# A change to a kernel

A Trainium2 kernel in raw Bass. Each change is traced through the code before it is run; then its result is given, and at the end why.

## The inputs

From the reference program:

~~~python
kernel_name = 'mk_conv_preact_d4_conv_nhwc64_r2_331e58'
~~~

The reference program's inputs, by name, type and shape:

~~~text
x: float32 [8, 128, 128, 32]
L0_conv_w1: float32 [32, 4]
L0_conv_wg: float32 [4, 32, 32]
L0_conv_w2: float32 [32, 4]
L1_conv_kernel: float32 [4, 4]
L2_conv_W_qk: float32 [288, 32]
L2_conv_b_qk: float32 [288]
L2_conv_temperature: float32 [4]
L3_conv_W1: float32 [32, 9]
L3_conv_b1: float32 [9]
L3_conv_gamma: float32 [32]
L3_conv_beta: float32 [32]
~~~

## The kernel

This version passes the check below.

~~~python
import numpy as np
import concourse.bass as bass
from concourse import mybir
from contextlib import ExitStack
P = 128
B, H, W, C = 8, 128, 128, 32
G = P // C
NS = B // G
PIX = W * H
MULTI = 4
HEADS, WS = 4, 8
CK = C // HEADS
NWIN = W // WS
N = WS * WS
TAPS = 4
PW, PH = 16, 8
OW = PW - TAPS + 1
OH = PH + TAPS - 1
STRIPS = -(-W // OW)
LAST_W = W - OW * (STRIPS - 1)
QUARTERS, QP = 4, 4
QH = QP * PH
COLS = 96
K9 = 9
BANK = 512
CHUNK = 4 * BANK
RING = 2
DEEP = 4
ROWS = 8
GN_EPS, BN_EPS, LEAKY = 1e-5, 1e-3, 0.3
FIELDS = [
    ("ident", P), ("wg", MULTI * G * C), ("w2", MULTI), ("fir", OW * OH), ("wk", P), ("temp", P), ("bk", P),
    ("wq", HEADS * N), ("bq", N), ("bkc", 1), ("tempc", 1), ("w9", COLS), ("b9", G * K9),
    ("shift", 3 * P), ("mean8", P), ("w1", MULTI), ("gamma", 1), ("beta", 1), ("gn_eps", 1), ("bn_eps", 1),
    ("root", 1), ("minus", 1),
]
AT, _n = {}, 0
for _name, _size in FIELDS:
    AT[_name] = (_n, _size)
    _n += _size
NCONST = _n
def build(nc, x, consts, choose, out):
    fp32 = mybir.dt.float32
    ALU = mybir.AluOpType
    ACT = mybir.ActivationFunctionType
    ds = bass.ds
    ctx = ExitStack()
    with ctx:
        def sb(name, cols):
            return ctx.enter_context(nc.sbuf_tensor(name, [P, cols], fp32))
        def sem(name):
            return ctx.enter_context(nc.semaphore(name))
        X = sb("X", NS * PIX)
        cst = sb("cst", NCONST)
        ST = sb("ST", NS * 4 * H)
        MW = NWIN * NWIN * (C + 1)
        work = sb("work", MW + 7168)
        stats = sb("stats", 64 * 6)
        mv = sb("mv", 2)
        co = sb("co", 16)
        l0s = sb("l0s", 2 * MULTI)
        warm = sb("warm", 2)
        ksum = sb("ksum", NWIN * NWIN)
        vall = sb("vall", 4 * NS)
        bns = sb("bns", 16)
        ps = ctx.enter_context(nc.psum_tensor("ps", [P, 8, BANK], fp32))
        X3 = X[:, :].rearrange("p (w h) -> p w h", h=H)
        X5 = X[:, :].rearrange("p (b w h) -> p b w h", w=W // 4, h=H)
        X4 = X[:, :].rearrange("p (j w h) -> p j w h", w=NWIN, h=H)
        def c(name, rows=slice(0, P)):
            a, n = AT[name]
            return cst[rows, a:a + n]
        ident = c("ident")
        wg = c("wg").rearrange("p (m n) -> p m n", m=MULTI)
        wq = c("wq").rearrange("p (h n) -> p h n", h=HEADS)
        shift = c("shift").rearrange("p (k n) -> p k n", k=3)
        rstd, nmr, minus_mean = co[:, 0:1], co[:, 1:2], co[:, 2:3]
        ve = co[:, 3:4]
        def columns(s, w):
            return X5[:, ds(s * 4, 4), ds(w, 1), :].rearrange("p b o h -> p (b o) h")
        def rows4(v):
            return v.rearrange("p (b h) -> p b h", b=4)
        def part(at, shape):
            n = int(np.prod(shape))
            v = work[:, at:at + n]
            names = "abcdef"[:len(shape)]
            pat = "p (" + " ".join(names) + ") -> p " + " ".join(names)
            return v.rearrange(pat, **{k: s for k, s in zip(names[1:], shape[1:])}), at + n
        LOADS, LW = 4, 8
        stage, _e = part(0, [LOADS, G, LW * C])
        lined, _ = part(_e, [RING, LW, G, C])
        yb, _e = part(0, [DEEP, CHUNK])
        zb, _e = part(_e, [RING, CHUNK])
        acc, _ = part(_e, [CHUNK])
        strip, _e = part(0, [RING, H, PW])
        patch, _ = part(_e, [DEEP, QP, P])
        mall, _e0 = part(0, [NWIN, NWIN, C + 1])
        xn, _e = part(_e0, [RING, NWIN, WS, WS])
        xw, _e = part(_e, [RING, 4, P])
        kh, _e = part(_e, [RING, 4, G, P])
        mh, _e = part(_e0, [RING, NWIN, G, C])
        rs, _e = part(_e, [RING, 4, P])
        qb, _ = part(_e, [RING, NWIN // 2, WS, WS])
        T, _e = part(0, [W + 2, G * K9])
        xc, _e = part(_e, [DEEP, BANK])
        s_rows, _e = part(_e, [W * G])
        sel, _e = part(_e, [W // 4, P])
        vb, _ = part(_e, [DEEP, BANK])
        row, _o = part(0, [ROWS, BANK])
        assert _o <= (W + 2) * G * K9 and LOADS * G * LW * C <= (W + 2) * G * K9 + DEEP * BANK
        ob, _ = part(_e, [RING, G, 4, 4, C])
        ring_sems = {}
        def rsem(name, owner, ring=RING):
            s = sem(name)
            ring_sems.setdefault(owner, []).append((s, ring))
            return s
        def after(n, ring=RING):
            return n + 1 + ring
        def slot(n):
            return n + 1
        s_const = sem("consts_loaded")
        s_ident = sem("ident_loaded")
        s_warm = sem("warm_set")
        s_stage = sem("stage_ended")
        s_passed = sem("wait_passed")
        s_load = [sem(f"chunk_loaded{u}") for u in range(LOADS)]
        s_lined = sem("chunk_lined_up")
        s_in = sem("bank_transposed")
        s_inst = sem("bank_measured")
        s_bank = sem("bank_copied")
        s_aggr = sem("moments_ready")
        s_pool = sem("pool_step")
        s_y = sem("y_ready")
        s_zp = sem("z_projected")
        s_zs = rsem("z_ready", "act")
        s_x1 = rsem("z_added", "dve")
        s_strip = sem("strip_ready")
        s_zero = sem("buffers_zeroed")
        s_zero0 = sem("first_buffer_zeroed")
        s_pt = sem("patches_transposed")
        s_pc = rsem("patches_copied", "act", DEEP)
        s_cv = rsem("pair_filtered", "pe", 2 * DEEP)
        s_x2 = rsem("pair_added", "dve", 2 * RING)
        s_xn = sem("windows_normalised")
        s_wt = sem("windows_projected")
        s_xw = rsem("xw_ready", "act")
        s_kh = rsem("kh_ready", "dve")
        s_m = rsem("m_summed", "pe")
        s_mc = rsem("m_copied", "act")
        s_sp = sem("sums_projected")
        s_qb = sem("query_bias_ready")
        s_xb = rsem("query_bias_added", "dve")
        s_mh = sem("mh_ready")
        s_r = sem("r_summed")
        s_rc = rsem("r_copied", "act")
        s_xt = rsem("r_transposed", "pe")
        s_x3 = rsem("x3_written", "dve")
        s_xc = sem("x3n_ready")
        s_tp = rsem("t_projected", "pe", DEEP)
        s_td = rsem("t_stored", "dve", DEEP)
        s_sm = sem("s_summed")
        s_ss = sem("s_stored")
        s_sel = sem("sel_loaded")
        s_sc = sem("s_spread")
        s_v = rsem("v_ready", "dve", DEEP)
        s_g = sem("bn_step")
        s_fc = sem("out_s_spread")
        s_fv = rsem("out_v_ready", "dve", DEEP)
        s_fy = sem("out_y_ready")
        s_fl = sem("out_l_ready")
        s_fo = sem("out_sum_ready")
        s_ft = rsem("out_transposed", "pe", ROWS)
        s_fe = rsem("out_chunk_ready", "act", DEEP)
        s_out = [sem(f"chunk_stored{u}") for u in range(RING)]
        STAGES = 9
        UNITS = PIX // CHUNK * MULTI
        ENG = 5
        def alone(eng):
            eng.sem_inc(s_passed, 1)
        def stage_end(eng, s, k):
            eng.drain().then_inc(s_stage, 1)
            eng.wait_ge(s_stage, s * (STAGES * ENG) + (k + 1) * ENG)
            alone(eng)
        def start_rings(eng, owner):
            for s, ring in ring_sems.get(owner, []):
                eng.sem_inc(s, ring)
        def spread_s(s, n, bank):
            return nc.tensor.matmul(ps[:, bank, :], sel[:, n, :], ST[:, ds(s * (4 * H), 4 * H)], start=True, stop=True)
        block = ctx.enter_context(nc.Block())
        @block.sync
        def _(sp):
            def load(s, n, u):
                sp.dma_start(stage[:, u, :, :],
                             x[s * G:s * G + G, :, ds(n * LW, LW), :].rearrange("g h w c -> h g (w c)")
                             ).then_inc(s_load[u], 16)
            sp.dma_start(ident, consts[:, 0:P]).then_inc(s_ident, 16)
            for u in range(LOADS):
                load(0, u, u)
            sp.dma_start(cst[:, P:NCONST], consts[:, P:NCONST]).then_inc(s_const, 16)
            for s in range(NS):
                with sp.Fori(1, W // LW // LOADS) as i:
                    for u in range(LOADS):
                        sp.wait_ge(s_lined, i * 4 + (s * 16 + u - 3))
                        alone(sp)
                        load(s, i * LOADS + u, u)
                for k in range(STAGES):
                    if k == 5:
                        sp.dma_start(sel[:, :, :], choose[:, :, :]).then_inc(s_sel, 16)
                    if k == 7 and s + 1 < NS:
                        for u in range(LOADS):
                            load(s + 1, u, u)
                    sp.drain().then_inc(s_stage, 1)
                    sp.wait_ge(s_stage, s * (STAGES * ENG) + (k + 1) * ENG)
            with sp.Fori(0, NS) as s:
                with sp.Fori(0, 4) as i:
                    for u in range(RING):
                        sp.wait_ge(s_fe, after(s * 32 + i * 8 + (4 * u + 3), DEEP))
                        for g in range(G):
                            o = out.rearrange("i h (b w) c -> h i b (w c)", b=4)
                            o = o[:, ds(s * G + g, 1), :, ds(i * (8 * C) + 4 * C * u, 4 * C)].rearrange("h a b w -> h (a b) w")
                            sp.dma_start(o, ob[:, u, g, :, :, :].rearrange("p b w c -> p b (w c)")).then_inc(s_out[u], 16)
            for u in range(RING):
                sp.wait_ge(s_out[u], NS * 4 * 64 + 64)
        @block.tensor
        def _(pe):
            start_rings(pe, "pe")
            pe.sem_inc(s_in, 2 * RING)
            pe.sem_inc(s_r, 2 * RING)
            pe.wait_ge(s_ident, 16)
            with pe.Fori(0, NS) as s:
                with pe.Fori(0, W // LW // LOADS) as i:
                    for u in range(LOADS):
                        pe.wait_ge(s_lined, s * 16 + i * 4 + (u + 1))
                        for b in range(2):
                            pe.wait_ge(s_bank, s * 32 + i * 8 + (2 * u + b + 1))
                            for w in range(4):
                                last = pe.transpose(ps[:, 2 * u + b, w * H:(w + 1) * H],
                                                    lined[:, u % 2, 4 * b + w, :, :].rearrange("p g c -> p (g c)"), ident)
                            last.then_inc(s_in, 1)
                stage_end(pe, s, 0)
                with pe.Fori(0, PIX // CHUNK) as i:
                    for m in range(MULTI):
                        k = s * UNITS + i * MULTI + m
                        pe.wait_ge(s_y, k + 1)
                        pe.wait_ge(s_zs, slot(k))
                        for b in range(4):
                            last = pe.matmul(ps[:, 4 * (m % 2) + b, :], wg[:, m, :], yb[:, m, b * BANK:(b + 1) * BANK],
                                             start=True, stop=True)
                        last.then_inc(s_zp, 1)
                stage_end(pe, s, 1)
                def to_patches(t, u, q):
                    nn = (s * STRIPS + t) * QUARTERS + q
                    if q == 0:
                        pe.wait_ge(s_strip, s * STRIPS + t + 1)
                    pe.wait_ge(s_pc, slot(nn))
                    for k in range(QP):
                        rows = strip[:, u, q * QH + k * PH:q * QH + (k + 1) * PH, :]
                        last = pe.transpose(ps[:, q, k * P:k * P + P], rows.rearrange("p h w -> p (h w)"), ident)
                    last.then_inc(s_pt, 1)
                def filtered(t, q):
                    nn = (s * STRIPS + t) * QUARTERS + q
                    pe.wait_ge(s_pc, after(nn, DEEP))
                    for par in range(2):
                        pe.wait_ge(s_x2, slot(nn * 2 + par))
                        for k in range(par, QP, 2):
                            last = pe.matmul(ps[:, DEEP + 2 * (q % 2) + par, k // 2 * (OW * OH):(k // 2 + 1) * (OW * OH)],
                                             patch[:, q, k, :], c("fir"), start=True, stop=True)
                        last.then_inc(s_cv, 1)
                def two_strips(t, last=False):
                    for u in range(2):
                        for q in range(QUARTERS):
                            t1, q1 = u + (q + 1) // QUARTERS, (q + 1) % QUARTERS
                            if not (last and t1 == 2):
                                to_patches(t + t1, t1 % 2, q1)
                            filtered(t + u, q)
                to_patches(0, 0, 0)
                with pe.Fori(0, STRIPS // 2 - 1) as i:
                    two_strips(i * 2)
                two_strips(STRIPS - 2, last=True)
                stage_end(pe, s, 2)
                def project(w1, n, xu, hf):
                    nn = s * 32 + n
                    if hf == 0:
                        pe.wait_ge(s_xn, s * 16 + w1 + 1)
                    pe.wait_ge(s_xw, slot(nn))
                    pe.wait_ge(s_kh, slot(nn))
                    for what, bank in ((ident, 0), (c("wk"), 2)):
                        for pp in range(4):
                            h1 = 2 * (4 * hf + pp)
                            px = xn[:, xu, h1:h1 + 2, :, :].rearrange("p h j i -> p (h j i)")
                            o = ps[:, bank + hf, pp * P:pp * P + P]
                            if bank == 0:
                                pe.transpose(o, px, what)
                            else:
                                last = pe.matmul(o, px, what, start=True, stop=True)
                    last.then_inc(s_wt, 1)
                def m_sum(n, u):
                    nn = s * 32 + n
                    pe.wait_ge(s_xw, after(nn))
                    pe.wait_ge(s_kh, after(nn))
                    pe.wait_ge(s_mc, slot(nn))
                    for pp in range(4):
                        for g in range(G):
                            last = pe.matmul(ps[C * g:C * g + C, 4 + u, pp * P:pp * P + P],
                                             xw[:, u, pp, C * g:C * g + C], kh[:, u, pp, g, :],
                                             start=True, stop=True)
                    last.then_inc(s_m, 1)
                project(0, 0, 0, 0)
                project(0, 1, 0, 1)
                m_sum(0, 0)
                with pe.Fori(0, 7) as i:
                    for u in range(2):
                        w1 = i * 2 + (u + 1)
                        project(w1, w1 * 2, 1 - u, 0)
                        m_sum(w1 * 2 - 1, 1)
                        project(w1, w1 * 2 + 1, 1 - u, 1)
                        m_sum(w1 * 2, 0)
                project(15, 30, 1, 0)
                m_sum(29, 1)
                project(15, 31, 1, 1)
                m_sum(30, 0)
                m_sum(31, 1)
                pe.wait_ge(s_mc, after(s * 32 + 31))
                pe.matmul(ps[:, 6, 0:NWIN * NWIN], c("wk"), mall[:, :, :, C:C + 1].rearrange("p a b o -> p (a b o)"),
                          start=True, stop=True).then_inc(s_sp, 1)
                stage_end(pe, s, 3)
                def r_sum(w1, n, mu, hf):
                    nn = s * 32 + n
                    if hf == 0:
                        pe.wait_ge(s_mh, s * 16 + w1 + 1)
                    pe.wait_ge(s_rc, slot(nn))
                    for hp in range(2):
                        for hd in range(HEADS):
                            mvg = mh[:, mu, 8 * hf + hp:8 * hf + hp + 7:2, :, hd * CK:hd * CK + CK]
                            o = ps[N * hp:N * hp + N, hf, :].rearrange("p (q g d) -> p q g d", q=4, g=G)
                            last = pe.matmul(o[:, :, :, hd * CK:hd * CK + CK], wq[:, hd, :], mvg,
                                             start=(hd == 0), stop=(hd == HEADS - 1))
                    last.then_inc(s_r, 1)
                def r_back(n, u):
                    nn = s * 32 + n
                    pe.wait_ge(s_rc, after(nn))
                    pe.wait_ge(s_x3, slot(nn))
                    for q in range(4):
                        last = pe.transpose(ps[:, 2 + u, q * P:q * P + P], rs[:, u, q, :], ident)
                    last.then_inc(s_xt, 1)
                r_sum(0, 0, 0, 0)
                r_sum(0, 1, 0, 1)
                r_back(0, 0)
                with pe.Fori(0, 7) as i:
                    for u in range(2):
                        w1 = i * 2 + (u + 1)
                        r_sum(w1, w1 * 2, 1 - u, 0)
                        r_back(w1 * 2 - 1, 1)
                        r_sum(w1, w1 * 2 + 1, 1 - u, 1)
                        r_back(w1 * 2, 0)
                r_sum(15, 30, 1, 0)
                r_back(29, 1)
                r_sum(15, 31, 1, 1)
                r_back(30, 0)
                r_back(31, 1)
                stage_end(pe, s, 4)
                with pe.Fori(0, 8) as i:
                    for u in range(DEEP):
                        nn = s * 32 + i * DEEP + u
                        pe.wait_ge(s_xc, nn + 1)
                        pe.wait_ge(s_td, slot(nn))
                        for w in range(4):
                            last = pe.matmul(ps[:, u, w * COLS:w * COLS + COLS], xc[:, u, w * H:w * H + H], c("w9"),
                                             start=True, stop=True)
                        last.then_inc(s_tp, 1)
                stage_end(pe, s, 5)
                for k in range(K9):
                    ki, kj = divmod(k, 3)
                    mvg = T[:, 2 - kj:2 - kj + W, :].rearrange("p w (g k) -> p w g k", k=K9)[:, :, :, k]
                    last = pe.matmul(ps[:, 7, :], shift[:, ki, :], mvg, start=(k == 0), stop=(k == K9 - 1))
                last.then_inc(s_sm, 1)
                pe.wait_ge(s_ss, s + 1)
                for b in range(4):
                    last = pe.transpose(ps[:, 6, b * H:b * H + H], s_rows[:, b * P:b * P + P], ident)
                last.then_inc(s_sm, 1)
                stage_end(pe, s, 6)
                pe.wait_ge(s_sel, s * 16 + 16)
                for n in range(32):
                    pe.wait_ge(s_v, slot(s * 32 + n))
                    spread_s(s, n, n % DEEP).then_inc(s_sc, 1)
                stage_end(pe, s, 7)
                stage_end(pe, s, 8)
            pe.wait_ge(s_g, 2)
            pe.matmul(ps[:, DEEP, 0:NS], c("mean8"), bns[:, 0:2], start=True, stop=True).then_inc(s_g, 1)
            pe.wait_ge(s_g, 7)
            pe.matmul(ps[:, DEEP + 1, 0:NS], c("mean8"), bns[:, 4:6], start=True, stop=True).then_inc(s_g, 1)
            with pe.Fori(0, NS) as s:
                def out_s(n):
                    pe.wait_ge(s_fv, slot(s * 32 + n))
                    spread_s(s, n, n % DEEP).then_inc(s_fc, 1)
                def out_t(n):
                    nn = s * 32 + n
                    pe.wait_ge(s_fo, nn + 1)
                    pe.wait_ge(s_fe, slot(nn))
                    for w in range(4):
                        last = pe.transpose(ps[:, DEEP + n % DEEP, w * P:w * P + P], row[:, n % ROWS, w * H:w * H + H],
                                            ident)
                    last.then_inc(s_ft, 1)
                for n in range(DEEP + 1):
                    out_s(n)
                for n in range(32):
                    if n + DEEP + 1 < 32:
                        out_s(n + DEEP + 1)
                    out_t(n)
        @block.scalar
        def _(act):
            start_rings(act, "act")
            act.sem_inc(s_bank, 8)
            act.wait_ge(s_warm, 1)
            act.sem_inc(s_out[0], 64)
            act.sem_inc(s_out[1], 64)
            with act.Fori(0, NS) as s:
                with act.Fori(0, 4) as i:
                    for b in range(8):
                        act.wait_ge(s_inst, s * 32 + i * 8 + b + 1)
                        act.activation(X[:, ds(s * PIX + i * 8 * BANK + b * BANK, BANK)], ps[:, b, :], ACT.Copy
                                       ).then_inc(s_bank, 1)
                act.activation(warm[:, 1:2], warm[:, 0:1], ACT.Gelu)
                stage_end(act, s, 0)
                def gelu_y(i, m):
                    act.activation(yb[:, m, :], X[:, ds(s * PIX + i * CHUNK, CHUNK)], ACT.Gelu,
                                   scale=l0s[:, m:m + 1], bias=l0s[:, MULTI + m:MULTI + m + 1]).then_inc(s_y, 1)
                def gelu_z(i, m):
                    k = s * UNITS + i * MULTI + m
                    act.wait_ge(s_zp, k + 1)
                    act.wait_ge(s_x1, slot(k))
                    act.activation(zb[:, m % 2, :], ps[:, 4 * (m % 2):4 * (m % 2) + 4, :].rearrange("p a b -> p (a b)"),
                                   ACT.Gelu).then_inc(s_zs, 1)
                gelu_y(0, 0)
                gelu_y(0, 1)
                with act.Fori(0, PIX // CHUNK - 1) as i:
                    for m in range(MULTI):
                        gelu_y(i + (m + 2) // MULTI, (m + 2) % MULTI)
                        gelu_z(i, m)
                for m in range(MULTI):
                    if m + 2 < MULTI:
                        gelu_y(PIX // CHUNK - 1, m + 2)
                    gelu_z(PIX // CHUNK - 1, m)
                stage_end(act, s, 1)
                with act.Fori(0, STRIPS) as t:
                    for q in range(QUARTERS):
                        nn = (s * STRIPS + t) * QUARTERS + q
                        act.wait_ge(s_pt, nn + 1)
                        act.wait_ge(s_cv, slot(nn * 2 + 1))
                        act.activation(patch[:, q, :, :].rearrange("p a b -> p (a b)"), ps[:, q, :], ACT.Copy
                                       ).then_inc(s_pc, 1)
                stage_end(act, s, 2)
                def copy_xw(n, u):
                    nn = s * 32 + n
                    act.wait_ge(s_wt, nn + 1)
                    act.wait_ge(s_m, slot(nn))
                    act.activation(xw[:, u, :, :].rearrange("p a b -> p (a b)"), ps[:, u, :], ACT.Copy
                                   ).then_inc(s_xw, 1)
                def copy_m(n, u):
                    nn = s * 32 + n
                    act.wait_ge(s_m, after(nn))
                    src = ps[:, 4 + u, :].rearrange("p (a b) -> p a b", b=N)[:, :, 0:C + 1]
                    dst = work[:, ds(n * (8 * (C + 1)), 8 * (C + 1))].rearrange("p (a b) -> p a b", b=C + 1)
                    act.activation(dst, src, ACT.Copy).then_inc(s_mc, 1)
                copy_xw(0, 0)
                with act.Fori(0, 15) as i:
                    for u in range(2):
                        copy_xw(i * 2 + (u + 1), 1 - u)
                        copy_m(i * 2 + u, u)
                copy_xw(31, 1)
                copy_m(30, 0)
                copy_m(31, 1)
                stage_end(act, s, 3)
                def spread_m(w1, u):
                    act.wait_ge(s_r, s * 32 + w1 * 2 + 2)
                    for g in range(G):
                        src = work[C * g:C * g + C, ds(w1 * (NWIN * (C + 1)), NWIN * (C + 1))
                                   ].rearrange("p (a b) -> p a b", b=C + 1)[:, :, 0:C]
                        last = act.activation(mh[C * g:C * g + C, u, :, g, :], src, ACT.Copy)
                    last.then_inc(s_mh, 1)
                def copy_r(n, u):
                    nn = s * 32 + n
                    act.wait_ge(s_r, after(nn) + RING)
                    act.wait_ge(s_xt, slot(nn))
                    act.activation(rs[:, u, :, :].rearrange("p a b -> p (a b)"), ps[:, u, :], ACT.Copy
                                   ).then_inc(s_rc, 1)
                act.wait_ge(s_zero0, s + 1)
                spread_m(0, 0)
                act.wait_ge(s_zero, s * 2 + 2)
                with act.Fori(0, 7) as i:
                    for u in range(2):
                        w1 = i * 2 + u
                        spread_m(w1 + 1, 1 - u)
                        copy_r(w1 * 2, 0)
                        copy_r(w1 * 2 + 1, 1)
                spread_m(15, 1)
                for n in range(28, 32):
                    copy_r(n, n % 2)
                stage_end(act, s, 4)
                with act.Fori(0, 8) as i:
                    for u in range(DEEP):
                        nn = s * 32 + i * DEEP + u
                        act.wait_ge(s_tp, slot(nn))
                        act.activation(xc[:, u, :], X[:, ds(s * PIX + i * (DEEP * BANK) + u * BANK, BANK)], ACT.Identity,
                                       scale=rstd, bias=nmr).then_inc(s_xc, 1)
                for k in range(5, STAGES):
                    stage_end(act, s, k)
            for s in range(NS):
                def norm(n, u):
                    act.wait_ge(s_fv, after(s * 32 + n, DEEP))
                    act.activation(row[:, u, :], row[:, u, :], ACT.Identity, scale=bns[:, 12 + s:13 + s],
                                   bias=bns[:, 15:16]).then_inc(s_fy, 1)
                def lay(n, j, k, i):
                    act.wait_ge(s_ft, after(s * 32 + n, ROWS))
                    if j == 0:
                        act.wait_ge(s_out[k], s * 256 + i * 64 + 64)
                    o = ob[:, k, :, :, j, :].rearrange("p g b c -> p b g c")
                    act.activation(o, ps[:, DEEP + j, :].rearrange("p (b g c) -> p b g c", b=4, g=G), ACT.Copy
                                   ).then_inc(s_fe, 1)
                LEAD = 4
                for n in range(LEAD):
                    norm(n, n)
                with act.Fori(0, 3) as i:
                    for j in range(8):
                        norm(i * 8 + (j + LEAD), (j + LEAD) % ROWS)
                        lay(i * 8 + j, j % 4, j // 4, i)
                for j in range(8):
                    if j + LEAD < 8:
                        norm(24 + j + LEAD, j + LEAD)
                    lay(24 + j, j % 4, j // 4, 3)
        @block.vector
        def _(dve):
            start_rings(dve, "dve")
            with dve.Fori(0, NS) as s:
                def measure(i, u):
                    for b in range(2 * u, 2 * u + 2):
                        dve.wait_ge(s_in, after(s * 32 + i * 8 + b) + RING)
                        dve.bn_stats(stats[:, ds(i * 48 + 6 * b, 6)], ps[:, b, :]).then_inc(s_inst, 1)
                def moments(n):
                    dve.drain()
                    dve.bn_aggr(mv[:, :], stats[:, 0:6 * n]).then_inc(s_aggr, 1)
                with dve.Fori(0, 4) as i:
                    for u in range(LOADS):
                        dve.wait_ge(s_load[u], s * 64 + i * 16 + 16)
                        dve.wait_ge(s_in, s * 32 + i * 8 + (2 * u + 2))
                        dve.tensor_copy(lined[:, u % 2, :, :, :],
                                        stage[:, u, :, :].rearrange("p g (w c) -> p w g c", c=C)).then_inc(s_lined, 1)
                        if u:
                            measure(i, u - 1)
                    measure(i, LOADS - 1)
                moments(32)
                stage_end(dve, s, 0)
                with dve.Fori(0, PIX // CHUNK) as i:
                    x_in = X[:, ds(s * PIX + i * CHUNK, CHUNK)]
                    for m in range(MULTI):
                        k = s * UNITS + i * MULTI + m
                        dve.wait_ge(s_zs, after(k))
                        dve.wait_ge(s_x1, slot(k) + 1)
                        dve.scalar_tensor_tensor(acc if m < MULTI - 1 else x_in, zb[:, m % 2, :],
                                                 c("w2")[:, m:m + 1], acc if m else x_in, ALU.mult, ALU.add
                                                 ).then_inc(s_x1, 1)
                    dve.wait_ge(s_x1, after(k))
                    alone(dve)
                    for b in range(4):
                        dve.bn_stats(stats[:, ds(i * 24 + 6 * b, 6)], X[:, ds(s * PIX + i * CHUNK + b * BANK, BANK)])
                moments(32)
                stage_end(dve, s, 1)
                def norm_strip(t, u, lo, hi):
                    dve.tensor_scalar(strip[:, u, :, lo:hi].rearrange("p h w -> p w h"),
                                      X3[:, ds(s * W + t * OW + (lo - 1), hi - lo), :], rstd, nmr,
                                      ALU.mult, ALU.add).then_inc(s_strip, 1)
                def add_quarter(t, q, ow):
                    nn = ((s * STRIPS + t) * QUARTERS + q) * 2
                    for par in range(2):
                        dve.wait_ge(s_cv, after(nn + par, 2 * DEEP))
                        dve.wait_ge(s_x2, after(nn + par - 1, 2 * RING))
                        src = ps[:, DEEP + 2 * (q % 2) + par, 0:2 * OW * OH].rearrange("p (k w h) -> p w k h", k=2, h=OH)
                        top = q * QH + par * PH - 2
                        parts = ((0, 2),)
                        if top < 0 or top + 2 * PH + OH > H:
                            parts = ((0, 1), (1, 2))
                        for a, b in parts:
                            h0 = top + a * 2 * PH
                            if b - a == 2:
                                v = X3[:, ds(s * W + t * OW, ow), h0:h0 + 4 * PH]
                                v = v.rearrange("p w (k h) -> p w k h", k=2)[:, :, :, 0:OH]
                                add = src[:, 0:ow]
                            else:
                                lo, n = max(0, -h0), min(OH, H - h0)
                                v = X3[:, ds(s * W + t * OW, ow), h0 + lo:h0 + n]
                                add = src[:, 0:ow, a, lo:n]
                            last = dve.tensor_tensor(v, v, add, ALU.add)
                        last.then_inc(s_x2, 1)
                def measure_quarter(t, q, ow):
                    nn = ((s * STRIPS + t) * QUARTERS + q) * 2
                    dve.wait_ge(s_x2, after(nn + (2 if q < QUARTERS - 1 else 1), 2 * RING))
                    alone(dve)
                    dve.bn_stats(stats[:, ds(t * (6 * QUARTERS) + 6 * q, 6)],
                                 X3[:, ds(s * W + t * OW, ow), q * QH:(q + 1) * QH])
                def add_strip(t, ow, nxt=None):
                    dve.wait_ge(s_strip, s * STRIPS + t + (2 if ow == OW else 1))
                    add_quarter(t, 0, ow)
                    for q in range(1, QUARTERS):
                        add_quarter(t, q, ow)
                        measure_quarter(t, q - 1, ow)
                    if nxt:
                        if nxt[3] < PW:
                            dve.memset(strip[:, 1, :, nxt[3]:PW], 0.0)
                        norm_strip(*nxt)
                    measure_quarter(t, QUARTERS - 1, ow)
                dve.memset(strip[:, 0, :, 0:1], 0.0)
                norm_strip(0, 0, 1, PW)
                norm_strip(1, 1, 0, PW)
                with dve.Fori(0, STRIPS // 2 - 2) as i:
                    for u in range(2):
                        add_strip(i * 2 + u, OW, (i * 2 + (u + 2), u, 0, PW))
                add_strip(STRIPS - 4, OW, (STRIPS - 2, 0, 0, PW))
                add_strip(STRIPS - 3, OW, (STRIPS - 1, 1, 0, LAST_W + 1))
                add_strip(STRIPS - 2, OW)
                add_strip(STRIPS - 1, LAST_W)
                moments(STRIPS * QUARTERS)
                stage_end(dve, s, 2)
                def norm_windows(w1, u):
                    dve.tensor_scalar(xn[:, u, :, :, :].rearrange("p h j i -> p j i h"),
                                      X4[:, ds(s * 8, 8), ds(w1, 1), :].rearrange("p j a (i h) -> p (j a) i h", i=WS),
                                      rstd, nmr, ALU.mult, ALU.add).then_inc(s_xn, 1)
                def keys(n, u):
                    nn = s * 32 + n
                    dve.wait_ge(s_wt, nn + 1)
                    dve.wait_ge(s_m, slot(nn))
                    for hp in range(2):
                        rows = slice(N * hp, N * hp + N)
                        k_in = ps[rows, 2 + u, :].rearrange("p (a g d) -> p a g d", a=4, g=G)
                        bias = c("bk", rows).rearrange("p (o g d) -> p o g d", o=1, g=G).broadcast_to([N, 4, G, C])
                        o = kh[rows, u, :, :, N * hp:N * hp + C]
                        last = dve.tensor_tensor(o, k_in, bias, ALU.add)
                    last.then_inc(s_kh, 1)
                dve.wait_ge(s_zero, s * 2 + 1)
                norm_windows(0, 0)
                norm_windows(1, 1)
                with dve.Fori(0, 7) as i:
                    for u in range(2):
                        w1 = i * 2 + u
                        keys(w1 * 2, 0)
                        keys(w1 * 2 + 1, 1)
                        norm_windows(w1 + 2, u)
                for n in range(28, 32):
                    keys(n, n % 2)
                dve.wait_ge(s_sp, s + 1)
                dve.scalar_tensor_tensor(ksum[:, :], c("bkc").broadcast_to([P, NWIN * NWIN]), float(N),
                                         ps[:, 6, 0:NWIN * NWIN], ALU.mult, ALU.add)
                stage_end(dve, s, 3)
                dve.memset(mh[:, 0, :, :, :], 0.0).then_inc(s_zero0, 1)
                with dve.Fori(0, 16) as i:
                    def half_windows(hf):
                        return X3[:, ds(s * W + i * WS, WS), 64 * hf:64 * hf + 64]
                    def measure_x3(hf):
                        dve.wait_ge(s_x3, after(s * 32 + i * 2 + hf))
                        alone(dve)
                        dve.bn_stats(stats[:, ds(i * 12 + 6 * hf, 6)], half_windows(hf))
                    def windows(hf):
                        return half_windows(hf).rearrange("p j (q i) -> p j q i", i=WS)
                    for hf in range(2):
                        dve.wait_ge(s_qb, s * 32 + i * 2 + (hf + 1))
                        dve.tensor_tensor(windows(hf), windows(hf), qb[:, hf, :, :, :].rearrange("p q j i -> p j q i"),
                                          ALU.add).then_inc(s_xb, 1)
                    for hf in range(2):
                        nn = s * 32 + i * 2 + hf
                        dve.wait_ge(s_xt, after(nn))
                        dve.wait_ge(s_xb, after(nn))
                        src = ps[:, 2 + hf, :].rearrange("p (q j i) -> p j q i", j=WS, i=WS)
                        dve.tensor_tensor(windows(hf), windows(hf), src, ALU.add).then_inc(s_x3, 1)
                    measure_x3(0)
                    measure_x3(1)
                moments(32)
                stage_end(dve, s, 4)
                with dve.Fori(0, 8) as i:
                    for u in range(DEEP):
                        nn = s * 32 + i * DEEP + u
                        dve.wait_ge(s_tp, after(nn, DEEP))
                        o = T[:, ds(i * (4 * DEEP) + 4 * u + 1, 4), :]
                        bias = c("b9").rearrange("p (o n) -> p o n", o=1).broadcast_to([P, 4, G * K9])
                        src = ps[:, u, 0:4 * COLS].rearrange("p (w n) -> p w n", n=COLS)[:, :, 0:G * K9]
                        dve.tensor_tensor(o, src, bias, ALU.add).then_inc(s_td, 1)
                dve.drain()
                dve.memset(T[:, 0:2, :], 0.0)
                dve.memset(T[:, W:W + 2, :], 0.0)
                stage_end(dve, s, 5)
                dve.wait_ge(s_sm, s * 2 + 1)
                dve.tensor_copy(s_rows[:, :], ps[:, 7, :]).then_inc(s_ss, 1)
                dve.wait_ge(s_sm, s * 2 + 2)
                dve.tensor_copy(ST[:, ds(s * (4 * H), 4 * H)], ps[:, 6, :])
                stage_end(dve, s, 6)
                with dve.Fori(0, 8) as i:
                    def measure_v(u):
                        dve.wait_ge(s_v, after(s * 32 + i * DEEP + u, DEEP))
                        alone(dve)
                        dve.bn_stats(stats[:, ds(i * (6 * DEEP) + 6 * u, 6)], vb[:, u, :])
                    for u in range(DEEP):
                        dve.wait_ge(s_sc, s * 32 + i * DEEP + (u + 1))
                        dve.scalar_tensor_tensor(rows4(vb[:, u, :]), columns(s, i * DEEP + u), minus_mean,
                                                 rows4(ps[:, u, :]), ALU.add, ALU.mult).then_inc(s_v, 1)
                        if u:
                            measure_v(u - 1)
                    measure_v(DEEP - 1)
                moments(32)
                stage_end(dve, s, 7)
                dve.tensor_copy(vall[:, ds(s * 4, 2)], mv[:, :])
                dve.tensor_copy(vall[:, ds(s * 4 + 2, 1)], rstd)
                dve.tensor_copy(vall[:, ds(s * 4 + 3, 1)], minus_mean)
                stage_end(dve, s, 8)
            dve.wait_ge(s_g, 3)
            va = vall[:, :].rearrange("p (s k) -> p k s", k=4)
            steps = [3]
            def step(ins):
                ins.then_inc(s_g, 1)
                steps[0] += 1
                dve.wait_ge(s_g, steps[0])
            step(dve.tensor_reduce(bns[:, 8:9], ps[:, DEEP, 0:NS], mybir.AxisListType.X, ALU.add))
            step(dve.tensor_scalar(bns[:, 4:6], bns[:, 0:2], bns[:, 8:9], None, ALU.subtract))
            step(dve.tensor_tensor(bns[:, 4:6], bns[:, 4:6], bns[:, 4:6], ALU.mult))
            dve.tensor_tensor(bns[:, 4:6], bns[:, 4:6], bns[:, 2:4], ALU.add).then_inc(s_g, 1)
            dve.wait_ge(s_g, 8)
            steps[0] = 8
            step(dve.tensor_reduce(bns[:, 9:10], ps[:, DEEP + 1, 0:NS], mybir.AxisListType.X, ALU.add))
            dve.wait_ge(s_g, 11)
            steps[0] = 11
            step(dve.tensor_tensor(bns[:, 11:12], bns[:, 10:11], c("gamma"), ALU.mult))
            step(dve.tensor_tensor(bns[:, 12:14], va[:, 2, :], bns[:, 11:12].broadcast_to([P, 2]), ALU.mult))
            step(dve.tensor_tensor(bns[:, 14:15], bns[:, 8:9], bns[:, 11:12], ALU.mult))
            step(dve.tensor_tensor(bns[:, 15:16], c("beta"), bns[:, 14:15], ALU.subtract))
            for s in range(NS):
                def scaled(n, u):
                    dve.wait_ge(s_fc, n + (s * 32 + 1))
                    dve.wait_ge(s_ft, slot(n + s * 32))
                    dve.scalar_tensor_tensor(rows4(row[:, u, :]), columns(s, n), vall[:, 4 * s + 3:4 * s + 4],
                                             rows4(ps[:, u % DEEP, :]), ALU.add, ALU.mult).then_inc(s_fv, 1)
                def leaky(n, u):
                    dve.wait_ge(s_fy, n + (s * 32 + 1))
                    dve.scalar_tensor_tensor(row[:, u, :], row[:, u, :], LEAKY, row[:, u, :], ALU.mult, ALU.max
                                             ).then_inc(s_fl, 1)
                scaled(0, 0)
                scaled(1, 1)
                with dve.Fori(0, 32 // ROWS - 1) as i:
                    for u in range(ROWS):
                        scaled(i * ROWS + (u + 2), (u + 2) % ROWS)
                        leaky(i * ROWS + u, u)
                for n in range(32 - ROWS, 32):
                    if n + 2 < 32:
                        scaled(n + 2, (n + 2) % ROWS)
                    leaky(n, n % ROWS)
        @block.gpsimd
        def _(pool):
            pool.memset(warm[:, :], 0.0).then_inc(s_warm, 1)
            pool.wait_ge(s_const, 16)
            pool.tensor_tensor(c("wk"), c("wk"), c("temp"), ALU.mult)
            pool.tensor_tensor(c("bk"), c("bk"), c("temp"), ALU.mult)
            pool.tensor_tensor(c("bkc"), c("bkc"), c("tempc"), ALU.mult)
            PS = 18
            with pool.Fori(0, NS) as s:
                cnt = [0]
                def step(ins):
                    cnt[0] += 1
                    ins.then_inc(s_pool, 1)
                    pool.wait_ge(s_pool, s * PS + cnt[0])
                    alone(pool)
                def coefficients(k):
                    pool.wait_ge(s_aggr, s * 5 + k + 1)
                    step(pool.tensor_tensor(ve, mv[:, 1:2], c("gn_eps"), ALU.add))
                    step(pool.tensor_tensor(rstd, ve, c("root"), ALU.pow))
                    step(pool.tensor_tensor(minus_mean, mv[:, 0:1], c("minus"), ALU.mult))
                    step(pool.tensor_tensor(nmr, minus_mean, rstd, ALU.mult))
                coefficients(0)
                step(pool.tensor_tensor(l0s[:, 0:MULTI], c("w1"), rstd.broadcast_to([P, MULTI]), ALU.mult))
                step(pool.tensor_tensor(l0s[:, MULTI:2 * MULTI], c("w1"), nmr.broadcast_to([P, MULTI]), ALU.mult))
                stage_end(pool, s, 0)
                coefficients(1)
                stage_end(pool, s, 1)
                pool.memset(kh[:, :, :, :, :], 0.0)
                pool.drain()
                for hp in range(2):
                    last = pool.memset(kh[N * hp:N * hp + N, :, :, :, N * hp + C:N * hp + C + 1], 1.0)
                last.then_inc(s_zero, 1)
                pool.drain()
                coefficients(2)
                stage_end(pool, s, 2)
                stage_end(pool, s, 3)
                pool.memset(mh[:, 1, :, :, :], 0.0).then_inc(s_zero, 1)
                with pool.Fori(0, NWIN) as w1:
                    for hf in range(2):
                        half = NWIN // 2
                        pool.wait_ge(s_xb, slot(s * 32 + w1 * 2 + hf))
                        pool.tensor_tensor(
                            qb[:, hf, :, :, :].rearrange("p q j i -> p q (j i)"),
                            c("bq").rearrange("p (o n) -> p o n", o=1).broadcast_to([P, half, N]),
                            ksum[:, ds(w1 * NWIN + hf * half, half)].rearrange("p (q o) -> p q o", o=1
                                                                               ).broadcast_to([P, half, N]),
                            ALU.mult).then_inc(s_qb, 1)
                coefficients(3)
                assert cnt[0] == PS
                stage_end(pool, s, 4)
                stage_end(pool, s, 5)
                stage_end(pool, s, 6)
                stage_end(pool, s, 7)
                stage_end(pool, s, 8)
            va = vall[:, :].rearrange("p (s k) -> p k s", k=4)
            pool.tensor_tensor(bns[:, 0:2], va[:, 0, :], va[:, 2, :], ALU.mult).then_inc(s_g, 1)
            pool.tensor_tensor(bns[:, 2:4], va[:, 1, :], va[:, 2, :], ALU.mult)
            pool.drain()
            pool.tensor_tensor(bns[:, 2:4], bns[:, 2:4], va[:, 2, :], ALU.mult).then_inc(s_g, 1)
            pool.wait_ge(s_g, 9)
            pool.tensor_tensor(bns[:, 10:11], bns[:, 9:10], c("bn_eps"), ALU.add).then_inc(s_g, 1)
            pool.wait_ge(s_g, 10)
            pool.tensor_tensor(bns[:, 10:11], bns[:, 10:11], c("root"), ALU.pow).then_inc(s_g, 1)
            with pool.Fori(0, NS) as s:
                with pool.Fori(0, 32 // ROWS) as i:
                    for u in range(ROWS):
                        n = i * ROWS + u
                        pool.wait_ge(s_fl, s * 32 + i * ROWS + (u + 1))
                        pool.tensor_tensor(rows4(row[:, u, :]), columns(s, n), rows4(row[:, u, :]), ALU.add
                                           ).then_inc(s_fo, 1)
def constants(w1, wg, w2, fir, W_qk, b_qk, temperature, W9, b9, gamma, beta):
    t = np.zeros((P, NCONST), np.float32)
    def put(name, a):
        at, n = AT[name]
        t[:, at:at + n] = np.asarray(a, np.float32).reshape(P, n)
    put("ident", np.eye(P))
    a = np.zeros((G, C, MULTI, G, C), np.float32)
    for j in range(G):
        a[j, :, :, j] = wg.transpose(2, 0, 1)
    put("wg", a)
    put("w2", np.tile(w2, (G, 1)))
    a = np.zeros((PH, PW, OW, OH), np.float32)
    for h in range(PH):
        for w in range(PW):
            for j in range(max(0, w - TAPS + 1), min(OW, w + 1)):
                a[h, w, j, h:h + TAPS] = fir[::-1, w - j]
    put("fir", a)
    a = np.zeros((G, C, G, C), np.float32)
    for g in range(G):
        a[g, :, g] = W_qk[N * HEADS:].T
    put("wk", a)
    heads = np.repeat(temperature, CK)
    put("temp", np.broadcast_to(np.tile(heads, G), (P, P)))
    put("bk", np.broadcast_to(np.tile(b_qk[N * HEADS:], G), (P, P)))
    put("bkc", np.tile(b_qk[N * HEADS:], G))
    put("tempc", np.tile(heads, G))
    q = W_qk[:N * HEADS].reshape(HEADS, WS, WS, C).transpose(3, 0, 2, 1)
    put("wq", np.broadcast_to(q[None], (G, C, HEADS, WS, WS)))
    bq = b_qk[:N * HEADS].reshape(HEADS, WS, WS).transpose(0, 2, 1).reshape(HEADS, N)
    put("bq", np.tile(np.repeat(bq, CK, axis=0), (G, 1)))
    a = np.zeros((G, C, COLS), np.float32)
    for g in range(G):
        a[g, :, g * K9:(g + 1) * K9] = W9
    put("w9", a)
    put("b9", np.broadcast_to(np.tile(b9, G), (P, G * K9)))
    a = np.zeros((P, 3, P), np.float32)
    for k in range(3):
        for h in range(1, H - 1):
            a[h, k, h + k - 1] = 1
    put("shift", a)
    put("mean8", np.tile(np.eye(C), (G, G)) / B)
    put("w1", np.tile(w1, (G, 1)))
    put("gamma", np.tile(gamma, G))
    put("beta", np.tile(beta, G))
    for name, v in (("gn_eps", GN_EPS), ("bn_eps", BN_EPS), ("root", -0.5), ("minus", -1.0)):
        put(name, np.full(P, v))
    return t
def kernel(x, L0_conv_w1, L0_conv_wg, L0_conv_w2, L1_conv_kernel, L2_conv_W_qk, L2_conv_b_qk, L2_conv_temperature,
           L3_conv_W1, L3_conv_b1, L3_conv_gamma, L3_conv_beta):
    import concourse.bacc as bacc
    from concourse.bass_utils import run_bass_kernel_spmd
    weights = [np.asarray(a) for a in (
        L0_conv_w1, L0_conv_wg, L0_conv_w2, L1_conv_kernel, L2_conv_W_qk, L2_conv_b_qk, L2_conv_temperature,
        L3_conv_W1, L3_conv_b1, L3_conv_gamma, L3_conv_beta)]
    choose = np.zeros((W // 4, G, W // 4, G, C), np.float32)
    for w in range(W // 4):
        for g in range(G):
            choose[w, g, w, g] = 1
    arrays = {"x": np.ascontiguousarray(x), "consts": constants(*weights), "choose": choose.reshape(P, W // 4, P)}
    nc = bacc.Bacc("TRN2", target_bir_lowering=False, num_devices=1)
    ins = [nc.dram_tensor(k, a.shape, mybir.dt.float32, kind="ExternalInput").ap() for k, a in arrays.items()]
    out = nc.dram_tensor("out", (B, H, W, C), mybir.dt.float32, kind="ExternalOutput").ap()
    build(nc, *ins, out)
    return run_bass_kernel_spmd(nc, [arrays], core_ids=[0]).results[0]["out"]
~~~

## The check

Each version is built for the chip and then run in the instruction-level simulator with its race detector on. The run must end, and the outputs must be finite and agree with the reference within bounds. A version can fail by a data race, a semaphore race, a deadlock, NaN or inf, wrong values, a read of memory that it has not written, or a refusal by the build. The simulator fills memory that was never written with NaN and refuses most reads of bytes that still belong to an earlier tile. The race detector takes semaphore waits and drains, with what follows from them, as order. Queue order serves between TensorE's matmuls and transposes, except in the row-tile case below; on another engine it does not order a compute instruction's write after an earlier compute instruction's read, whatever the distance. It also counts as data races, when nothing orders them, two engines on one PSUM bank and 32-partition quadrant, reads included; two matmuls from different row tiles of one tiling mode into one bank and quadrant; and two Pool instructions in which different Q7 cores both read or both write the same 16 partitions, the cores being counted from each operand's start partition. A wait on an engine's compute instruction covers its earlier compute instructions. Most reads of SBUF or PSUM bytes last written under another tensor's name are refused, padding included.

## Change 1, to the kernel above

~~~diff
--- before.py
+++ after.py
@@ -186,6 +186,10 @@
                 eng.sem_inc(s, ring)
         def spread_s(s, n, bank):
             return nc.tensor.matmul(ps[:, bank, :], sel[:, n, :], ST[:, ds(s * (4 * H), 4 * H)], start=True, stop=True)
+        def norm_strip(eng, s, t, u, lo, hi):
+            eng.tensor_scalar(strip[:, u, :, lo:hi].rearrange("p h w -> p w h"),
+                              X3[:, ds(s * W + t * OW + (lo - 1), hi - lo), :], rstd, nmr,
+                              ALU.mult, ALU.add).then_inc(s_strip, 1)
         block = ctx.enter_context(nc.Block())
         @block.sync
         def _(sp):
@@ -565,10 +569,6 @@
                         dve.bn_stats(stats[:, ds(i * 24 + 6 * b, 6)], X[:, ds(s * PIX + i * CHUNK + b * BANK, BANK)])
                 moments(32)
                 stage_end(dve, s, 1)
-                def norm_strip(t, u, lo, hi):
-                    dve.tensor_scalar(strip[:, u, :, lo:hi].rearrange("p h w -> p w h"),
-                                      X3[:, ds(s * W + t * OW + (lo - 1), hi - lo), :], rstd, nmr,
-                                      ALU.mult, ALU.add).then_inc(s_strip, 1)
                 def add_quarter(t, q, ow):
                     nn = ((s * STRIPS + t) * QUARTERS + q) * 2
                     for par in range(2):
@@ -597,26 +597,18 @@
                     alone(dve)
                     dve.bn_stats(stats[:, ds(t * (6 * QUARTERS) + 6 * q, 6)],
                                  X3[:, ds(s * W + t * OW, ow), q * QH:(q + 1) * QH])
-                def add_strip(t, ow, nxt=None):
+                def add_strip(t, ow):
                     dve.wait_ge(s_strip, s * STRIPS + t + (2 if ow == OW else 1))
                     add_quarter(t, 0, ow)
                     for q in range(1, QUARTERS):
                         add_quarter(t, q, ow)
                         measure_quarter(t, q - 1, ow)
-                    if nxt:
-                        if nxt[3] < PW:
-                            dve.memset(strip[:, 1, :, nxt[3]:PW], 0.0)
-                        norm_strip(*nxt)
                     measure_quarter(t, QUARTERS - 1, ow)
                 dve.memset(strip[:, 0, :, 0:1], 0.0)
-                norm_strip(0, 0, 1, PW)
-                norm_strip(1, 1, 0, PW)
-                with dve.Fori(0, STRIPS // 2 - 2) as i:
-                    for u in range(2):
-                        add_strip(i * 2 + u, OW, (i * 2 + (u + 2), u, 0, PW))
-                add_strip(STRIPS - 4, OW, (STRIPS - 2, 0, 0, PW))
-                add_strip(STRIPS - 3, OW, (STRIPS - 1, 1, 0, LAST_W + 1))
-                add_strip(STRIPS - 2, OW)
+                norm_strip(dve, s, 0, 0, 1, PW)
+                norm_strip(dve, s, 1, 1, 0, PW)
+                with dve.Fori(0, STRIPS - 1) as t:
+                    add_strip(t, OW)
                 add_strip(STRIPS - 1, LAST_W)
                 moments(STRIPS * QUARTERS)
                 stage_end(dve, s, 2)
@@ -782,6 +774,18 @@
                     last = pool.memset(kh[N * hp:N * hp + N, :, :, :, N * hp + C:N * hp + C + 1], 1.0)
                 last.then_inc(s_zero, 1)
                 pool.drain()
+                def next_strip(t, u, hi):
+                    pool.wait_ge(s_pt, (s * STRIPS + t - 1) * QUARTERS)
+                    alone(pool)
+                    norm_strip(pool, s, t, u, 0, hi)
+                with pool.Fori(1, STRIPS // 2 - 1) as i:
+                    for u in range(2):
+                        next_strip(i * 2 + u, u, PW)
+                next_strip(STRIPS - 2, 0, PW)
+                pool.wait_ge(s_pt, (s * STRIPS + STRIPS - 2) * QUARTERS)
+                alone(pool)
+                pool.memset(strip[:, 1, :, LAST_W + 1:PW], 0.0)
+                norm_strip(pool, s, STRIPS - 1, 1, 0, LAST_W + 1)
                 coefficients(2)
                 stage_end(pool, s, 2)
                 stage_end(pool, s, 3)
~~~

### Trace

1. The diff, hunk by hunk.
 - Hunk 1 adds a shared `norm_strip(eng, s, t, u, lo, hi)`: reads `X3`, `rstd`, `nmr`, writes `strip`, increments `s_strip`.
 - Hunk 2 removes the DVE-only `norm_strip`.
 - Hunk 3 drops `nxt` from `add_strip`. DVE normalises only strips 0 and 1, and one loop `Fori(0, STRIPS - 1)` runs the adds.
 - Hunk 4 has Pool normalise strips 2 to 9, gated by `s_pt`, and zero the tail of `strip[:, 1]`.

2. Constants. OW = 13, STRIPS = ceil(128/13) = 10 and LAST_W = 128 - 117 = 11. Pool's `Fori(1, 4)` with u in 0, 1 gives t = 2 to 7. Then `next_strip(8, 0, PW)` and strip 9 in slot 1 with hi = 12 follow. Each sample therefore makes 2 + 8 = 10 increments of `s_strip`, matching the `s * STRIPS` base. DVE's loop runs t = 0 to 8, with strip 9 after it, so the adds are complete.

3. Is the Pool operation legal? It is an SBUF-to-SBUF `tensor_scalar` with [P, 1] fp32 scalars and no PSUM operand. The strip slice spans 128 x 16 columns and X spans 16 x 128, so the rearranged shapes agree. For strip 9 both widths are 12: X columns 116 to 127, in bounds. The memset covers 12 to 15, so the slot is fully written. Closed.

4. Is the slot free when Pool writes it? `pool.wait_ge(s_pt, (s * STRIPS + t - 1) * QUARTERS)` at t = 2, s = 0 waits for 4, which is all four quarters of strip 0, the former owner of slot 0. At t = 5 it waits for 16, strips 0 to 3 transposed, with strip 3 the former owner of slot 1. At t = 9 it waits for 32, strips 0 to 7. PE reads before each write are covered, and so is the memset. DVE's writes to slot 0 precede PE's use of it. For slot 1, s_pt = 8 lies behind PE's wait for `s_strip` >= 2, so that protection depends on what the value 2 means.

5. Are halo reads ordered against adds? Strip t reads columns 13t-1 to 13t+14. Add t-1 writes up to 13t-1, and it waits for `s_strip` >= t+1, meant to cover strips 0 to t. At t = 2, norm reads 25 to 40 and add 1 (columns 13 to 25) waits for 3. In the middle, norm 5 reads from 64, and add 4 (52 to 64) waits for 6. At the end, add 8 (104 to 116) waits for 10, and strip 9 reads from 116. The scheme holds if increments arrive in strip order.

6. Do they arrive in that order? `s_strip` now has two incrementing engines. The sequence intended is DVE strip 0 (1), DVE strip 1 (2), Pool strip 2 (3). The question is whether Pool's strip 2 is ordered after DVE's strip 1.

7. Follow s = 0. Pool needs s_pt >= 4. PE runs `to_patches(0, 0, 0)`, waiting for `s_strip` >= 1 only, since the wait stands under `if q == 0`. Then `two_strips` runs patches for nn = 1, filtered nn = 0, patches nn = 2, filtered nn = 1, patches nn = 3. That last one brings s_pt to 4, before `to_patches` for strip 1 at q = 3.

8. Could another wait on that path carry DVE's strip 1 along?
 - `pe.wait_ge(s_pc, slot(nn))` asks for 1 to 4, and `s_pc` starts at DEEP = 4.
 - `filtered` waits `s_pc` after(nn, 4) = 5 and 6, from ACT copies. Those copies wait for s_pt and `s_cv` slot(nn * 2 + 1) = 2 and 4, and `s_cv` starts at 8.
 - `filtered` waits `s_x2` slot = 1, 2, 3, 4 for nn = 0 and 1, and `s_x2` starts at 2 * RING = 4. No DVE add is needed.
 
 Nothing on the path demands more than the first DVE increment. The stage barrier before it orders only earlier work. For later samples the bases move alike and the same slack remains.

9. Hence Pool's strip 2 increment and DVE's strip 1 increment are unordered. PE's wait for strip 1, `pe.wait_ge(s_strip, s * STRIPS + t + 1)` = 2, can be met by strip 0 plus Pool's strip 2, while slot 1 is still being written by DVE. DVE's own `dve.wait_ge(s_strip, s * STRIPS + t + (2 if ow == OW else 1))` = 2 at t = 0 can be met the same way. Add 0 writes column 12, which norm 1 reads, and queue order does not place a DVE write after an earlier read. The same pair of increments makes two waits ambiguous.

10. Would timing hide it? DVE issues both norms back to back, while Pool's strip 2 follows sixteen transposes, copies, filters and its own 2048-element pass. In time DVE's increment likely lands first. The detector goes by semaphore waits and drains, and neither places it first. The Trainium skill's overview says engines run in parallel and synchronise only through semaphores, so likely timing is no order.

11. Remaining places.
 - The `rstd` rewrite by `coefficients(2)` waits for `s_aggr`, raised after add 9, which waits for `s_strip` = 10, so Pool's reads are done.
 - The pre-existing kh memset lies at offsets 11520 to 15615 of `work`, clear of strip and patch, which end at 6144.
 - Removing the norm between add and measure leaves `measure_quarter`'s own `s_x2` wait in place.

12. Deadlock? Pool strip t+1 needs strip t-1 transposed. Its fourth quarter is reached after filtering quarter 1, with `s_x2` slack of four pairs, so it needs no add of strip t. Add t needs strip t+1 only. No cycle closes.

13. Weighing: counts, slots, shapes and halo columns are consistent, and deadlock is excluded. The fault is `s_strip` shared by DVE and Pool with the second and third increments unordered, so waits for value 2 can be met by either. The resulting strip and X overlaps are data-race symptoms of that same ambiguity. The forecast is a semaphore race at the first strips of the first sample.

Verdict before the run: it fails with a semaphore race (chance of passing: 10 in 100).

### Result

The version failed with a semaphore race.

~~~text
SemaphoreRace: Pool (I-4297) increments semaphore 119:strip_ready from 2 to 3 and is not ordered after DVE (I-4786)'s wait for it >= 2, which can be met by DVE (I-2978) (incremented it to 2) and also by this update: on hardware the wait may pass after either.
~~~

## Trying a fix

Step 9 found this. DVE's I-2978, the strip 1 norm, brings `s_strip` to 2; I-4786 holds DVE's wait for 2 before add 0; Pool's I-4297, the strip 2 norm, goes from 2 to 3. Pool must wait for both DVE norms first.

~~~diff
--- before.py
+++ after.py
@@ -779,4 +779,6 @@
                     alone(pool)
                     norm_strip(pool, s, t, u, 0, hi)
+                pool.wait_ge(s_strip, s * STRIPS + 2)
+                alone(pool)
                 with pool.Fori(1, STRIPS // 2 - 1) as i:
                     for u in range(2):
~~~

Only DVE's two norms can meet Pool's new wait, so all eight Pool increments follow the increments that the waits for 2 count. Later increments come from Pool alone and in strip order. DVE issues both norms without needing Pool, so no deadlock arises. Counts stay at ten per sample. Slot reuse is held by `s_pt` and halo columns by `s_strip`; the remaining risk is a second fault that the first message hid. Chance of passing: 90 in 100.

The patched version passed the check.

The pass confirms that ordering Pool's strip 2 increment after both DVE norms cures the fault; no chip ran it. Pool gives up only starting strip 2 before strip 1 is normalised. Raising PE's first wait of each sample to `s * STRIPS + 2` would put the same order into Pool's `s_pt` gate, at the cost of holding strip 0's transposes until strip 1 is normalised; that version was not run. "DVE issues both norms without needing Pool" is false: they read `rstd` and `nmr` from `coefficients(1)`, though that precedes the new wait.

## Why change 1 failed

The deciding rule follows from the message: an increment that a `>=` wait did not count, but by which that wait can also be met, must be ordered after that wait, or after the updates that the wait is meant to count. In the passing kernel one engine made every `s_strip` increment, and strip 2's came after add 0's wait in DVE's own program.

The message says hardware may pass after either update. On a chip, Pool's increment follows a long PE, ACT and Pool chain; no run here shows whether one would ever meet the bad order.

The trace in hindsight. The forecast was right. Steps 7 and 8 decided it: `s_pt` = 4 needs only the first `s_strip` increment, because the waits on `s_pc` and `s_x2` for 1 to 4 fit inside the preloads of 4.

Step 12 is false in "Add t needs strip t+1 only": the add also waits `dve.wait_ge(s_cv, after(nn + par, 2 * DEEP))`, so it needs strip t's pairs filtered. No deadlock follows, and the patched version, with the `s_pt` gates unchanged, ran to its end.

Step 10's doubt about timing is settled for the checker only. The pass of the patched version shows that the check found no second fault behind the first.

To carry over. When part of a sequence of increments moves to another engine, check for each wait value on the shared semaphore whether the new engine's increment can arrive before the old engine's. Trace its gate back through preloaded ring semaphores, which may demand less than they seem to.
